# A change to a kernel

A Trainium2 kernel in raw Bass. Each change is traced through the code before it is run; then its result is given, and at the end why.

## The inputs

From the reference program:

~~~python
kernel_name = 'mk_xattn_ffn_d1_seqx_r4_f78b94'
~~~

The reference program's inputs, by name, type and shape:

~~~text
x: float32 [4, 512, 256]
ctx_1024: float32 [4, 1024, 256]
mask_BxS2_ik0: int32 [4, 1024]
L0_xattn_w_q: float32 [256, 256]
L0_xattn_w_k: float32 [256, 256]
L0_xattn_w_v: float32 [256, 256]
L0_xattn_w_o: float32 [256, 256]
L0_ffn_ln1_weight: float32 [256]
L0_ffn_ln1_bias: float32 [256]
L0_ffn_ln2_weight: float32 [256]
L0_ffn_ln2_bias: float32 [256]
L0_ffn_qkv_weight: float32 [384, 256]
L0_ffn_proj_weight: float32 [256, 256]
L0_ffn_router_weight: float32 [8, 256]
L0_ffn_moe_w1: float32 [8, 256, 512]
L0_ffn_moe_w2: float32 [8, 512, 256]
~~~

## The kernel

This version passes the check below. Parts that the changes do not touch are left out, as marked.

~~~python
import numpy as np
import concourse.bass as bass
from concourse import mybir
from contextlib import ExitStack
F32 = mybir.dt.float32
F32R = mybir.dt.float32r
BF16 = mybir.dt.bfloat16
I32 = mybir.dt.int32
ALU = mybir.AluOpType
ACT = mybir.ActivationFunctionType
AX = mybir.AxisListType
P = 128
B, SQ, SK, D = 4, 512, 1024, 256
H, DK = 16, 16
KC = D // P
QT, KT = SQ // P, SK // P
NT = B * QT
EPS = 1e-5
# ... lines 19 to 27 stand in the diff
assert sum(MASK_PARTS) == MASKED * DK ** 0.5
def attention_jobs():
    def proj(b):
        jobs = [("xT", b)] + [("q", b, j) for j in range(QT)] + [("trq", b)]
# ... lines 32 to 71 stand in the diff
    def sb(name, shape, dt):
        return ctx.enter_context(nc.sbuf_tensor(name, shape, dt))
    def sem(name):
        return ctx.enter_context(nc.semaphore(name))
# ... lines 76 to 90 stand in the diff
    std = sb("std", [P, NT], F32)
    rstd = sb("rstd", [P, NT], F32)
    xT_hi = sb("xT_hi", [P, KC, SQ], F32R)
    xT_lo = sb("xT_lo", [P, KC, SQ], F32R)
    craw = sb("craw", [P, KC, 512], F32)
    c_hi = sb("c_hi", [P, KC, SK], F32R)
    c_lo = sb("c_lo", [P, KC, SK], F32R)
    rope_b = sb("rope_b", [P, 2, D], F32)
# ... lines 99 to 143 stand in the diff
        b, r = divmod(tile, QT + KT)
        return index[("trq", b) if r < QT else ("trk", b, (r - QT) // 4)]
    def piece_job(j):
        return 3 * j[1] + (0 if j[0] == "trq" else 1 + j[2])
    def pieces_stored(last, i):
        return sum(t % 2 == i for t in range(last + 1))
# ... lines 150 to 231 stand in the diff
        for i in range(2):
            nc.gpsimd.memset(vaug[i][:, :, :, DK:DK + 1], 1.0).then_inc(values_prepared, 1)
# ... lines 234 to 268 stand in the diff
                return
            act.wait_ge(pe_done, n + 1)
            src = wide[n % 2]
            if kind == "kv":
                b, kt = j[1:]
                if kt == 0:
                    if b < 2:
                        act.wait_ge(values_prepared, 3)
                    else:
                        act.wait_ge(pv_done, 32 * (b - 1))
                nc.scalar.activation(vaug[b % 2][:, kt, :, 0:DK],
                                     src[:, 1, 0:D].rearrange("p (h d) -> p h d", h=H), ACT.Copy).then_inc(act_done, 1)
                return
            if kind in ("xT", "oT"):
                m = last_before(n, ("q", "oP"))
                if m >= 0:
                    act.wait_ge(pe_done, m + 1)
# ... lines 286 to 297 stand in the diff
            if quad >= 1:
                act.wait_ge(pe_done, index[("out", quad - 1)] + 1)
# ... lines 300 to 306 stand in the diff
                if n >= NP:
                    act.wait_ge(pv_done, (n - NP) // 4 + 1)
                nc.scalar.activation(probs[:, n % NP, :], narrow[n % 3][:, :], ACT.Exp, scale=DK ** -0.5).then_inc(exp_done, 1)
            if g % 8 == 0 and g > 0:
# ... lines 311 to 317 stand in the diff
    def _(dve):
        steps = [0]
        def step(ins):
            steps[0] += 1
            ins.then_inc(dve_step, 1)
# ... lines 323 to 366 stand in the diff
            if kind in ("xT", "oT"):
                nc.vector.tensor_tensor(xT_lo[:, :, :], slot[:, :, :], xT_hi[:, :, :].bitcast(F32), ALU.subtract).then_inc(dve_done, 1)
                if kind == "xT" and j[1] + 1 < B:
                    key_tables(j[1] + 1)
                if j == ("xT", 0):
                    normalise(1)
                elif kind == "oT" and j[1] + 2 < B:
                    normalise(j[1] + 2)
            elif kind in ("q", "kv"):
                r = tile_number(j)
                if r >= 2:
                    before_last = [m for m in range(n) if jobs[m][0] in ("q", "kv")][-2]
                    dve.wait_ge(pool_done, pool_count(before_last))
                    if r >= 8:
                        dve.wait_ge(pe_done, transposed_by(r - 8) + 1)
                if kind == "q":
                    c, s = cos[:, j[2], :], sin[:, j[2], :]
                else:
# ... lines 385 to 406 stand in the diff
                if b > 0 and first == 0:
                    dve.wait_ge(pe_done, index[("oT", b - 1)] + 1)
                if j[1] > 0:
                    dve.wait_ge(dve_done, index[("out", j[1] - 1)] + 1)
                o = slot[:, 0, :].rearrange("p (q h e) -> p q h e", q=QT, e=32)
                step(nc.vector.reciprocal(rec[:, :].rearrange("p (q h e) -> p q h e", q=QT, e=1), o[:, :, :, DK:DK + 1]))
                settle()
                nc.vector.tensor_tensor(attn[:, :, first:first + 64].rearrange("p q (h d) -> p q h d", d=DK), o[:, :, :, 0:DK],
                                        rec[:, :].rearrange("p (q h e) -> p q h e", q=QT, e=1).to_broadcast([P, QT, 4, DK]),
                                        ALU.mult).then_inc(dve_done, 1)
            elif kind == "oP":
# ... lines 418 to 430 stand in the diff
        pe.wait_ge(values_prepared, 3)
        def project(out, hi, lo, t, w, cols=slice(0, D)):
            for i, (a, c) in enumerate(((hi, w_hi[w]), (hi, w_lo[w]), (lo, w_hi[w]))):
                for k in range(KC):
                    last = nc.tensor.matmul(out, a[:, k, P * t:P * t + P], c[:, k, cols],
                                            start=(i, k) == (0, 0), stop=(i, k) == (2, KC - 1))
            return last
        def job(j):
            n, kind = index[j], j[0]
            slot = wide[n % 2]
            if n >= 2:
                pe.wait_ge(dve_done, n - 1)
                if jobs[n - 2][0] == "kv":
                    pe.wait_ge(act_done, act_count(n - 2))
            if kind == "xT":
                pe.wait_ge(xn_set, QT * (j[1] + 1))
                for k in range(KC):
                    for t in range(QT):
                        last = nc.tensor.transpose(slot[:, k, P * t:P * t + P], xn[:, t, P * k:P * k + P], ident[:, :])
            elif kind == "q":
                if j[2] == 0:
                    m = index[("xT", j[1])]
                    pe.wait_ge(dve_done, m + 1)
                    pe.wait_ge(w_split, 1)
                last = project(slot[:, 0, 0:D], xT_hi, xT_lo, j[2], "q")
            elif kind == "kv":
                if j[2] == 0:
                    pe.wait_ge(c_split, j[1] + 1)
                    pe.wait_ge(w_split, 3)
                project(slot[:, 0, 0:D], c_hi, c_lo, j[2], "k")
                last = project(slot[:, 1, 0:D], c_hi, c_lo, j[2], "v")
            elif kind in ("trq", "trk"):
                b = j[1]
                first = (QT + KT) * b + (0 if kind == "trq" else QT + 4 * j[2])
                pe.wait_ge(pool_done, pool_count(last_before(n, ("q", "kv"))))
                for k in range(KC):
# ... lines 467 to 473 stand in the diff
                    last = nc.tensor.matmul(slot[:, k, :], qst[u % 3][0:R_MAX, h, P * qt:P * qt + P],
                                            kst[u % 3][0:R_MAX, h, 512 * k:512 * k + 512], start=True, stop=True)
# ... lines 476 to 482 stand in the diff
                    last = nc.tensor.transpose(slot[:, 0, P * qt:P * qt + P], outT[:, P * qt:P * qt + P], ident[:, :])
            elif kind == "oT":
                pe.wait_ge(dve_done, index[("out", 4 * j[1] + 3)] + 1)
                for k in range(KC):
                    for t in range(QT):
                        last = nc.tensor.transpose(slot[:, k, P * t:P * t + P], attn[:, t, P * k:P * k + P], ident[:, :])
            elif kind == "oP":
                pe.wait_ge(dve_done, index[("oT", j[1])] + 1)
                pe.wait_ge(w_split, 4)
# ... lines 492 to 507 stand in the diff
            if g % 32 == 0:
                pe.wait_ge(act_done, act_count(index[("kv", b, KT - 1)]))
            if kt == 0 and g > 0:
                pe.wait_ge(outT_set, g // 8)
            for hq in range(4):
                h = 4 * (g // 8 % 4) + hq
                last = nc.tensor.matmul(values[32 * hq:32 * hq + DK + 1, :], vaug[b % 2][:, kt, h, :], probs[:, (4 * g + hq) % NP, :],
                                        start=kt == 0, stop=kt == KT - 1)
# ... lines 516 to 528 stand in the diff
FC = F // P
REP = H // EH
QKV = D + 2 * EH * DK
LEAST = -3.4028234663852886e38
def expert_weights(nc, ctx, io):
    def sb(name, shape, dt):
        return ctx.enter_context(nc.sbuf_tensor(name, shape, dt))
    class Weights:
# ... lines 537 to 543 left out
        step = ctx.enter_context(nc.semaphore("expert_step"))
    return Weights
def load_expert(sp, nc, W, io, e):
    if e > 0:
        sp.wait_ge(W.split, e)
    sp.dma_start(W.raw1[:, :, :], io["w1"][e].rearrange("(k p) f -> p k f", p=P)).then_inc(W.arrived, 16)
    sp.dma_start(W.raw2[:, :, :], io["w2"][e].rearrange("(k p) d -> p k d", p=P)).then_inc(W.arrived, 16)
# ... lines 551 to 558 left out
def attention_and_router(nc, ctx, io, xt, y2_hi, y2_lo, gates, W, wide, narrow, values):
    def sb(name, shape, dt):
        return ctx.enter_context(nc.sbuf_tensor(name, shape, dt))
    def sem(name):
        return ctx.enter_context(nc.semaphore(name))
    ident = sb("ident2", [P, P], F32)
    wraw = sb("wraw2", [P, KC, QKV], F32)
# ... lines 566 to 570 left out
    stats, mv = sb("stats2", [P, NT, 6], F32), sb("mv2", [P, NT, 2], F32)
    varc, std, rstd = sb("varc2", [P, NT], F32), sb("std2", [P, NT], F32), sb("rstd2", [P, NT], F32)
# ... lines 573 to 586 left out
    which = sb("which", [P, NT, 8], mybir.dt.uint32)
    chosen = sb("chosen", [P, NT, E_], F32)
    const_in, wraw_in, w_split = sem("const_in2"), sem("wraw_in2"), sem("w_split2")
    var_set, std_set = sem("var_set2"), sem("std_set2")
# ... lines 591 to 596 left out
    dve_step = sem("dve_step2")
    def turn_full(turn):
        return 2 * min(turn + 1, 4) + max(0, min(turn + 1 - 4, 4)) + 2 * max(0, turn + 1 - 8)
    block = ctx.enter_context(nc.Block())
# ... lines 601 to 603 left out
    def _(sp):
        sp.dma_start(ident[:, :], io["ident"]).then_inc(const_in, 16)
        sp.dma_start(lncol[:, :, :], io["lncol"]).then_inc(const_in, 16)
        sp.dma_start(iota[:, :], io["iota"]).then_inc(const_in, 16)
        for n, (name, raw, _, _) in enumerate(weights):
            if n > 0:
                sp.wait_ge(w_split, n)
            sp.dma_start(raw, io[name].rearrange("(k p) n -> p k n", p=P)).then_inc(wraw_in, 16)
        for e in range(2):
            load_expert(sp, nc, W, io, e)
    @block.gpsimd
    def _(pool):
        for e in range(2):
            split_expert(pool, nc, W, e)
        pool.wait_ge(x2_set, 1)
        nc.gpsimd.tensor_tensor(xt[:, :, :], xt[:, :, :], h0[:, :, :], ALU.add).then_inc(residual_set, 1)
# ... lines 620 to 655 left out
        steps = [0]
        def step(ins):
            steps[0] += 1
            ins.then_inc(dve_step, 1)
        def settle():
            dve.wait_ge(dve_step, steps[0])
        def statistics(k, src):
            for t in range(NT):
                step(nc.vector.bn_stats(stats[:, t, :], src[:, t, :]))
            settle()
            for t in range(NT):
                step(nc.vector.bn_aggr(mv[:, t, :], stats[:, t, :]))
            settle()
            nc.vector.tensor_scalar_add(varc[:, :], mv[:, :, 1], EPS).then_inc(var_set, 1)
            dve.wait_ge(std_set, k + 1)
            step(nc.vector.reciprocal(rstd[:, :], std[:, :]))
            settle()
# ... lines 673 to 688 left out
        for n, (_, raw, hi, lo) in enumerate(weights):
# ... lines 690 to 724 left out
        step(nc.vector.tensor_reduce(topv, by_head, axis=AX.X, op=ALU.max))
# ... lines 726 to 728 left out
        step(nc.vector.tensor_reduce(denv, by_head, axis=AX.X, op=ALU.add))
# ... lines 730 to 787 left out
        for i, dst in ((0, gates), (1, chosen)):
# ... lines 789 to 848 left out
def experts(nc, ctx, io, xt, y2_hi, y2_lo, gates, W, wide, narrow, values, out):
    def sb(name, shape, dt):
        return ctx.enter_context(nc.sbuf_tensor(name, shape, dt))
    def sem(name):
        return ctx.enter_context(nc.semaphore(name))
# ... lines 854 to 864 left out
    block = ctx.enter_context(nc.Block())
    @block.sync
    def _(sp):
        for e in range(2, E_):
            load_expert(sp, nc, W, io, e)
        for c in range(NCH):
            sp.wait_ge(summed, TC * (chunks - NCH + c + 1))
            sp.dma_start(out[CH * c:CH * c + CH, :].rearrange("(t p) d -> p t d", p=P), xt[:, TC * c:TC * c + TC, :]).then_inc(stored, 16)
        sp.wait_ge(stored, 16 * NCH)
    @block.gpsimd
    def _(pool):
        for e in range(2, E_):
            pool.wait_ge(down_ready, TC * NCH * (e - 1))
            split_expert(pool, nc, W, e)
    @block.scalar
    def _(act):
        for m in range(chunks):
            for f in range(FC):
                act.wait_ge(up_ready, FC * m + f + 1)
                if m >= 2:
                    act.wait_ge(parts_set, FC * (m - 2) + f + 1)
                nc.scalar.activation(hid[m % 2][:, f, :], up_banks[f], ACT.Gelu_apprx_tanh).then_inc(gelu_done, 1)
    @block.vector
    def _(dve):
        def split(m):
            i = m % 2
            if m >= 2:
                dve.wait_ge(down_ready, TC * (m - 1))
            for f in range(FC):
                dve.wait_ge(gelu_done, FC * m + f + 1)
                nc.vector.tensor_copy(hid_hi[i][:, f, :], hid[i][:, f, :]).then_inc(hi_set, 1)
            for f in range(FC):
                dve.wait_ge(hi_set, FC * m + f + 1)
                nc.vector.tensor_tensor(hid_lo[i][:, f, :], hid[i][:, f, :], hid_hi[i][:, f, :].bitcast(F32), ALU.subtract).then_inc(parts_set, 1)
        split(0)
        for m in range(chunks):
            if m + 1 < chunks:
                split(m + 1)
            e, c = divmod(m, NCH)
            for j in range(TC):
                t = TC * c + j
                dve.wait_ge(down_ready, TC * m + j + 1)
                if e > 0:
                    dve.wait_ge(summed, TC * (m - NCH) + j + 1)
                nc.vector.scalar_tensor_tensor(out=xt[:, t, :], in0=down_banks[j][:, 0:D], scalar=gates[:, t, e:e + 1],
                                               in1=xt[:, t, :], op0=ALU.mult, op1=ALU.add).then_inc(summed, 1)
    @block.tensor
    def _(pe):
        def up(m):
# ... lines 914 to 917 left out
            for f in range(FC):
# ... lines 919 to 921 left out
                for i, (w, y) in enumerate(((W.w1_hi, y2_hi), (W.w1_hi, y2_lo), (W.w1_lo, y2_hi))):
                    for k in range(KC):
                        last = nc.tensor.matmul(up_banks[f], w[e % 2][:, k, rows], y[:, k, cols], start=(i, k) == (0, 0), stop=(i, k) == (2, KC - 1))
                last.then_inc(up_ready, 1)
        def down(m):
            e, i = m // NCH, m % 2
            pe.wait_ge(parts_set, FC * (m + 1))
            for j in range(TC):
# ... lines 930 to 933 left out
                for h, w in ((hid_hi, W.w2_hi), (hid_hi, W.w2_lo), (hid_lo, W.w2_hi)):
                    for f in range(FC):
                        last = nc.tensor.matmul(down_banks[j][:, 0:D], h[i][:, f, toks], w[e % 2][:, f, :], start=n == 0, stop=n == 3 * FC - 1)
                        n += 1
                last.then_inc(down_ready, 1)
        up(0)
        for m in range(chunks):
            if m + 1 < chunks:
                up(m + 1)
            down(m)
def tables():
# ... lines 945 to 952 stand in the diff
def program(nc, io, out):
    with ExitStack() as ctx:
        xt = ctx.enter_context(nc.sbuf_tensor("xt", [P, NT, D], F32))
        wide = [ctx.enter_context(nc.psum_tensor(f"wide{i}", [P, 2, 512], F32)) for i in range(2)]
        narrow = [ctx.enter_context(nc.psum_tensor(f"narrow{i}", [P, 512], F32)) for i in range(3)]
        values = ctx.enter_context(nc.psum_tensor("values", [P, 512], F32))
        with ExitStack() as part:
            cross_attention(nc, part, io, xt, wide, narrow, values)
        y2_hi = ctx.enter_context(nc.sbuf_tensor("y2_hi", [P, KC, NT * P], F32R))
        y2_lo = ctx.enter_context(nc.sbuf_tensor("y2_lo", [P, KC, NT * P], F32R))
# ... lines 963 to 967 left out
            experts(nc, part, io, xt, y2_hi, y2_lo, gates, W, wide, narrow, values, out)
def kernel(**inputs):
    import concourse.bacc as _bacc
    from concourse.bass_utils import run_bass_kernel_spmd as _run
    a = {k: np.asarray(v) for k, v in inputs.items()}
    T = np.ascontiguousarray
    arrays = {
        "x": T(a["x"].reshape(B * SQ, D)),
# ... lines 976 to 982 stand in the diff
        "w1": T(a["L0_ffn_moe_w1"]),
        "w2": T(a["L0_ffn_moe_w2"]),
        "lncol": T(np.stack([a["L0_ffn_ln1_weight"], a["L0_ffn_ln1_bias"], a["L0_ffn_ln2_weight"],
                             a["L0_ffn_ln2_bias"]]).reshape(4, KC, P).transpose(2, 0, 1)),
        **tables(),
    }
    nc = _bacc.Bacc("TRN2", target_bir_lowering=False, num_devices=1)
    io = {n: nc.dram_tensor("in_" + n, v.shape, mybir.dt.from_np(v.dtype), kind="ExternalInput").ap() for n, v in arrays.items()}
# ... lines 991 to 994 left out
~~~

## The check

Each version is built for the chip and then run in the instruction-level simulator with its race detector on. The run must end, and the outputs must be finite and agree with the reference within bounds. A version can fail by a data race, a semaphore race, a deadlock, NaN or inf, wrong values, a read of memory that it has not written, or a refusal by the build. The simulator fills memory that was never written with NaN and refuses most reads of bytes that still belong to an earlier tile.

## Change 1, to the kernel above

~~~diff
--- before.py
+++ after.py
@@ -19,9 +19,11 @@
 MASKED = -10000.0
 HH = H // 2
 UNITS = 2 * B
-Q_PIECES = (0, 0, 1, 1, 0, 2)
-K_PIECES = (0, 1, 0, 1, 2, 0)
-R_MASK = len(Q_PIECES) * DK
+CD = D // HH
+QUADS = 2 * UNITS
+GROUPS = QUADS * KT
+PIECE_RUNS = ((0, 3), (1, 2), (2, 1))
+R_MASK = sum(n for _, n in PIECE_RUNS) * DK
 R_MAX = R_MASK + 2
 R_ALL = R_MAX + 3
 MASK_PARTS = (-39936.0, -64.0)
@@ -32,40 +34,33 @@
         for g in range(2):
             jobs += [("kv", b, g * 4 + j) for j in range(4)] + [("trk", b, g)]
         return jobs
-    def maxes(u):
-        return [("max", u, h, qt) for qt in range(QT) for h in range(HH)]
-    cost = {"xT": 1.2, "q": .85, "kv": 1.3, "trq": 1.2, "trk": 1.2, "max": 1.13, "mxt": .7,
-            "out": .8, "oT": 1.2, "oP": 2.6}
-    before = proj(0) + maxes(0) + [("mxt", 0)]
-    places = []
-    for u in range(UNITS):
-        b, c = divmod(u, 2)
-        work = []
-        if c == 0:
-            m = maxes(u + 1)
-            work = m[:16] + (proj(b + 1) if b + 1 < B else []) + m[16:] + [("mxt", u + 1)]
-        elif b + 1 < B:
-            work = maxes(u + 1) + [("mxt", u + 1)]
-        total, spent, i = sum(cost[j[0]] for j in work), 0.0, 0
-        for g in range(16):
-            now = []
-            G = 16 * u + g
-            if g % 8 == 1 and G > 8:
-                now.append(("out", G // 8 - 1))
-            if g == 3 and c == 0 and b > 0:
-                now.append(("oT", b - 1))
-            if g == 4 and c == 0 and b > 0:
-                now.append(("oP", b - 1))
-            while i < len(work) and spent < total * (g + 1) / 15.5:
-                now.append(work[i])
-                spent += cost[work[i][0]]
-                i += 1
-            places.append(now)
-        places[-1] += work[i:]
-    after = [("out", 2 * UNITS - 1), ("oT", B - 1), ("oP", B - 1)]
+    def maxes(quad):
+        return [("max", quad, h, qt) for h in range(4) for qt in range(QT)] + [("mxt", quad)]
+    cost = {"xT": 1.5, "q": .85, "kv": 1.4, "trq": 2., "trk": 2., "max": 1.13, "mxt": 2.}
+    before = proj(0) + maxes(0)
+    places = [[] for _ in range(GROUPS)]
+    for b in range(B):
+        work = maxes(4 * b + 1) + maxes(4 * b + 2)
+        if b + 1 < B:
+            work += proj(b + 1) + maxes(4 * b + 3) + maxes(4 * b + 4)
+        else:
+            work += maxes(4 * b + 3)
+        first = max(32 * b - LEAD, 0)
+        last = 32 * b + 32 - LEAD if b + 1 < B else GROUPS - 8 - LEAD
+        total, spent = sum(cost[j[0]] for j in work), 0.0
+        for j in work:
+            places[first + int(spent / total * (last - first))].append(j)
+            spent += cost[j[0]]
+    for quad in range(QUADS - 1):
+        places[8 * quad + 9].append(("out", quad))
+    for b in range(B - 1):
+        places[32 * b + 34].insert(0, ("oT", b))
+        places[32 * b + 35].insert(0, ("oP", b))
+    after = [("out", QUADS - 1), ("oT", B - 1), ("oP", B - 1)]
     jobs = before + [j for now in places for j in now] + after
     index = {j: n for n, j in enumerate(jobs)}
     return index, before, places, after
+LEAD = 4
 def cross_attention(nc, ctx, io, xt, wide, narrow, values):
     index, before, places, after = attention_jobs()
     jobs = sorted(index, key=index.get)
@@ -76,15 +71,14 @@
     ident = sb("ident", [P, P], F32)
     w_hi = {w: sb(f"w{w}_hi", [P, KC, D], F32R) for w in "qkvo"}
     w_lo = {w: sb(f"w{w}_lo", [P, KC, D], F32R) for w in "qkvo"}
-    cos = sb("cos", [P, KT, DK], F32)
-    sin = sb("sin", [P, KT, DK], F32)
+    cos = sb("cos", [P, KT, CD], F32)
+    sin = sb("sin", [P, KT, CD], F32)
     mcol_i = sb("mcol_i", [P, B * KT], I32)
     mcol = sb("mcol", [P, B * KT], F32)
-    kcos = sb("kcos", [P, 2, KT, DK], F32)
-    ksin = sb("ksin", [P, 2, KT, DK], F32)
+    kcos = sb("kcos", [P, 2, KT, CD], F32)
+    ksin = sb("ksin", [P, 2, KT, CD], F32)
     mcoef = sb("mcoef", [2 * B, 1], F32)
     mrow = sb("mrow", [2 * B, SK], BF16)
-    ones = sb("ones", [8, 512], BF16)
     stats = sb("stats", [P, NT, 6], F32)
     mv = sb("mv", [P, NT, 2], F32)
     varc = sb("varc", [P, NT], F32)
@@ -99,45 +93,48 @@
     roped = sb("roped", [P, 8, D], F32)
     pieces = sb("pieces", [P, 2, 3, KC, 512], BF16)
     rest = sb("rest", [P, KC, 512], F32)
-    wraw = rest[:, :, 0:D]
     qst = [sb(f"qst{i}", [R_ALL, HH, SQ], BF16) for i in range(3)]
     kst = [sb(f"kst{i}", [R_ALL, HH, SK], BF16) for i in range(3)]
-    mx = [sb(f"mx{i}", [P, QT * HH], F32) for i in range(2)]
-    mxp = sb("mxp", [HH, 3, SQ], BF16)
+    mx = [sb(f"mx{i}", [P, QT * 4], F32) for i in range(2)]
+    mxp = sb("mxp", [4, 3, SQ], BF16)
     vaug = [sb(f"vaug{i}", [P, KT, H, DK + 1], F32) for i in range(2)]
-    NP = 8
+    NP = 7
     probs = sb("probs", [P, NP, SQ], F32)
-    mrow_i = probs[0:2 * B, 0:2, :].rearrange("r a n -> r (a n)").bitcast(I32)
+    wraw = {w: probs[:, n, :].rearrange("p (k d) -> p k d", k=KC) for n, w in enumerate("qkvo")}
+    mrow_i = probs[0:2 * B, 4:6, :].rearrange("r a n -> r (a n)").bitcast(I32)
+    ones = probs[0:8, 6, 0:256].bitcast(BF16)
     outT = sb("outT", [P, SQ], F32)
     rec = sb("rec", [P, 16], F32)
     attn = sb("attn", [P, QT, D], F32)
     xn = attn
     aT_hi, aT_lo = xT_hi, xT_lo
-    q_dram = nc.dram_tensor("q_pieces", [B, KC, 3, P, SQ], BF16, kind="Internal").ap()
-    m_dram = nc.dram_tensor("m_pieces", [UNITS, HH, 3, SQ], BF16, kind="Internal").ap()
-    k_dram = nc.dram_tensor("k_pieces", [B, KC, 3, P, SK], BF16, kind="Internal").ap()
+    q_dram = nc.dram_tensor("q_pieces", [B, 3, KC, P, SQ], BF16, kind="Internal").ap()
+    m_dram = nc.dram_tensor("m_pieces", [QUADS, 4, 3, SQ], BF16, kind="Internal").ap()
+    k_dram = nc.dram_tensor("k_pieces", [B, 3, KC, P, SK], BF16, kind="Internal").ap()
     x_in = [sem(f"x_in{b}") for b in range(B)]
     w_in, tab_in, c_in = sem("w_in"), sem("tab_in"), sem("c_in")
     ones_set, ones_in = sem("ones_set"), sem("ones_in")
     stack_in = [sem(f"stack_in{i}") for i in range(3)]
     maxrow_in, maxrow_out = sem("maxrow_in"), sem("maxrow_out")
     pieces_out = [sem(f"pieces_out{i}") for i in range(2)]
-    w_split, c_split, mask_set = sem("w_split"), sem("c_split"), sem("mask_set")
+    w_split, c_high, c_split, mask_set = sem("w_split"), sem("c_high"), sem("c_split"), sem("mask_set")
     var_set, std_set, xn_set, values_prepared = sem("var_set"), sem("std_set"), sem("xn_set"), sem("values_prepared")
-    dve_step, pool_step = sem("dve_step"), sem("pool_step")
+    dve_step = sem("dve_step")
     pe_done, dve_done, act_done, pool_done = sem("pe_done"), sem("dve_done"), sem("act_done"), sem("pool_done")
     score_ready, exp_done, pv_done, outT_set = sem("score_ready"), sem("exp_done"), sem("pv_done"), sem("outT_set")
-    STACK = 16 * (len(Q_PIECES) + len(K_PIECES) + 1)
+    STACK = 16 * (2 * len(PIECE_RUNS) + 1)
     SPLIT = ("xT", "trq", "trk", "mxt", "oT")
     ACT_KINDS = SPLIT + ("kv",)
-    POOL_KINDS = ("q", "kv", "trq", "trk", "mxt")
-    PIECED = ("trq", "trk", "mxt")
+    POOL_KINDS = ("q", "kv", "trq", "trk")
+    PIECED = ("trq", "trk")
     def act_count(n):
         return sum(j[0] in ACT_KINDS for j in jobs[:n + 1])
     def pool_count(n):
         return sum(j[0] in POOL_KINDS for j in jobs[:n + 1])
     def last_before(n, kinds):
         return max((m for m in range(n) if jobs[m][0] in kinds), default=-1)
+    high_context = {("trk", b, 1): 2 * b + 2 for b in range(B - 1)}
+    high_context |= {("mxt", max(4 * b - 1, 0)): 2 * b + 3 for b in range(B - 1)}
     def tile_number(j):
         return j[1] * (QT + KT) + (j[2] if j[0] == "q" else QT + j[2])
     def transposed_by(tile):
@@ -150,82 +147,85 @@
     block = ctx.enter_context(nc.Block())
     @block.sync
     def _(sp):
-        for b in range(B):
+        def load_x(b):
             sp.dma_start(xt[:, QT * b:QT * b + QT, :],
                          io["x"][SQ * b:SQ * b + SQ, :].rearrange("(t p) d -> p t d", p=P)).then_inc(x_in[b], 16)
+        def load_context(i):
+            if i > 0:
+                sp.wait_ge(c_split, i)
+            sp.dma_start(craw[:, :, :], io["ctxT"][:, 512 * i:512 * i + 512].rearrange("(k p) t -> p k t", p=P)).then_inc(c_in, 16)
+        def load_stack(u):
+            b, c = divmod(u, 2)
+            if u >= 3:
+                sp.wait_ge(score_ready, 64 * (u - 2))
+            row = 0
+            for piece, n in PIECE_RUNS:
+                rows = slice(row, row + DK * n)
+                sp.dma_start(qst[u % 3][rows, :, :].rearrange("r h t -> r (h t)"),
+                             q_dram[b, piece, c].rearrange("(d h) t -> d (h t)", h=HH)
+                             .unsqueeze(0).to_broadcast([n, DK, HH * SQ])).then_inc(stack_in[u % 3], 16)
+                sp.dma_start(kst[u % 3][rows, :, :].rearrange("r h t -> r (h t)"),
+                             k_dram[b, 0:n, c].rearrange("a (d h) t -> a d (h t)", h=HH)).then_inc(stack_in[u % 3], 16)
+                row += DK * n
+            sp.dma_start(kst[u % 3][R_MASK:R_MAX, :, :],
+                         mrow[2 * b:2 * b + 2, :].unsqueeze(1).to_broadcast([2, HH, SK])).then_inc(stack_in[u % 3], 16)
+        def load_max_rows(quad):
+            u, h = quad // 2, 4 * (quad % 2)
+            sp.wait_ge(dve_done, index[("mxt", quad)] + 1)
+            sp.dma_start(m_dram[quad], mxp[:, :, :]).then_inc(maxrow_out, 16)
+            sp.wait_ge(maxrow_out, 16 * (quad + 1))
+            sp.dma_start(qst[u % 3][R_MAX:R_ALL, h:h + 4, :], m_dram[quad].rearrange("h a t -> a h t")).then_inc(maxrow_in, 16)
+        def store_pieces(j):
+            sp.wait_ge(pool_done, pool_count(index[j]))
+            dst = q_dram[j[1]] if j[0] == "trq" else k_dram[j[1]][:, :, :, 512 * j[2]:512 * j[2] + 512]
+            sp.dma_start(dst.rearrange("a c p t -> p (a c) t"),
+                         pieces[:, piece_job(j) % 2, :, :, :].rearrange("p a c t -> p (a c) t")).then_inc(pieces_out[piece_job(j) % 2], 16)
+        def stacks(b):
+            store_pieces(("trq", b))
+            store_pieces(("trk", b, 0))
+            store_pieces(("trk", b, 1))
+            for i in range(2):
+                sp.wait_ge(pieces_out[i], 16 * pieces_stored(3 * b + 2, i))
+            load_stack(2 * b)
+            load_stack(2 * b + 1)
+        load_x(0)
+        load_context(0)
         for dst, name in ((ident[:, :], "ident"), (mcol_i[:, :], "mask_col"), (mrow_i, "mask_row"), (mcoef[:, :], "mask_coef")):
             sp.dma_start(dst, io[name]).then_inc(tab_in, 16)
         sp.dma_start(cos[:, :, :], io["cos"]).then_inc(tab_in, 16)
         sp.dma_start(sin[:, :, :], io["sin"]).then_inc(tab_in, 16)
-        def load_context(i):
-            if i > 0:
-                sp.wait_ge(c_split, i)
-            sp.dma_start(craw[:, :, :], io["ctxT"][:, 512 * i:512 * i + 512].rearrange("(k p) t -> p k t", p=P)).then_inc(c_in, 16)
-        load_context(0)
-        sp.wait_ge(ones_set, 1)
+        for b in range(1, B):
+            load_x(b)
+        load_context(1)
+        load_context(2)
+        sp.wait_ge(ones_in, 6 * 16)
+        sp.wait_ge(mask_set, 1)
+        stacks(0)
+        load_max_rows(0)
+        load_context(3)
+        for b in range(B):
+            load_max_rows(4 * b + 1)
+            load_max_rows(4 * b + 2)
+            if b + 1 < B:
+                stacks(b + 1)
+                if b + 2 < B:
+                    load_context(2 * b + 4)
+                load_max_rows(4 * b + 3)
+                if b + 2 < B:
+                    load_context(2 * b + 5)
+                load_max_rows(4 * b + 4)
+        load_max_rows(QUADS - 1)
+    @block.gpsimd
+    def _(pool):
+        nc.gpsimd.memset(ones[:, :], 1.0).then_inc(ones_set, 1)
         for i in range(3):
             for st, n in ((qst[i], HH), (kst[i], 2 * HH)):
-                sp.dma_start(st[R_MASK:R_ALL, :, :].rearrange("r h (a n) -> r (h a) n", n=512),
-                             ones[0:R_ALL - R_MASK, :].unsqueeze(1).to_broadcast([R_ALL - R_MASK, n, 512])).then_inc(ones_in, 16)
-        sp.wait_ge(ones_in, 6 * 16)
-        sp.wait_ge(mask_set, 1)
-        def load_stack(u):
-            b, c = divmod(u, 2)
-            if u >= 3:
-                sp.wait_ge(score_ready, 64 * (u - 2))
-            for g in range(len(Q_PIECES)):
-                rows = slice(DK * g, DK * g + DK)
-                sp.dma_start(qst[u % 3][rows, :, :],
-                             q_dram[b, c, Q_PIECES[g]].rearrange("(h d) t -> d h t", h=HH)).then_inc(stack_in[u % 3], 16)
-                sp.dma_start(kst[u % 3][rows, :, :],
-                             k_dram[b, c, K_PIECES[g]].rearrange("(h d) t -> d h t", h=HH)).then_inc(stack_in[u % 3], 16)
-            sp.dma_start(kst[u % 3][R_MASK:R_MAX, :, :],
-                         mrow[2 * b:2 * b + 2, :].unsqueeze(1).to_broadcast([2, HH, SK])).then_inc(stack_in[u % 3], 16)
-        def load_max_rows(u):
-            sp.wait_ge(pool_done, pool_count(index[("mxt", u)]))
-            sp.dma_start(m_dram[u], mxp[:, :, :]).then_inc(maxrow_out, 16)
-            sp.wait_ge(maxrow_out, 16 * (u + 1))
-            sp.dma_start(qst[u % 3][R_MAX:R_ALL, :, :], m_dram[u].rearrange("h a t -> a h t")).then_inc(maxrow_in, 16)
-        def store_pieces(j):
-            sp.wait_ge(pool_done, pool_count(index[j]))
-            for c in range(KC):
-                if j[0] == "trq":
-                    dst = q_dram[j[1], c]
-                else:
-                    dst = k_dram[j[1], c][:, :, 512 * j[2]:512 * j[2] + 512]
-                sp.dma_start(dst.rearrange("a p t -> p a t"), pieces[:, piece_job(j) % 2, :, c, :]).then_inc(pieces_out[piece_job(j) % 2], 16)
-        load_context(1)
-        for b in range(B):
-            store_pieces(("trq", b))
-            store_pieces(("trk", b, 0))
-            if b + 1 < B:
-                load_context(2 * b + 2)
-            store_pieces(("trk", b, 1))
-            if b + 1 < B:
-                load_context(2 * b + 3)
-            for i in range(2):
-                sp.wait_ge(pieces_out[i], 32 * pieces_stored(3 * b + 2, i))
-            load_stack(2 * b)
-            if b > 0:
-                load_max_rows(2 * b - 1)
-            load_stack(2 * b + 1)
-            load_max_rows(2 * b)
-        load_max_rows(UNITS - 1)
-    @block.gpsimd
-    def _(pool):
-        steps = [0]
-        def step(ins):
-            steps[0] += 1
-            ins.then_inc(pool_step, 1)
-            pool.wait_ge(pool_step, steps[0])
-        nc.gpsimd.memset(ones[:, :], 1.0).then_inc(ones_set, 1)
+                pool.wait_ge(ones_set, 1)
+                pool.dma_start(st[R_MASK:R_ALL, :, :].rearrange("r h (a n) -> r (h a) n", n=512),
+                               ones[0:R_ALL - R_MASK, :].unsqueeze(1).to_broadcast([R_ALL - R_MASK, n, 512])).then_inc(ones_in, 16)
         def split_context(i):
-            b, g = divmod(i, 2)
-            part = slice(512 * g, 512 * g + 512)
-            pool.wait_ge(c_in, 16 * (i + 1))
-            if b > 0:
-                pool.wait_ge(pe_done, index[("kv", b - 1, 4 * g + 3)] + 1)
-            step(nc.gpsimd.tensor_copy(c_hi[:, :, part], craw[:, :, :]))
+            part = slice(512 * (i % 2), 512 * (i % 2) + 512)
+            pool.wait_ge(c_high, i + 1)
             nc.gpsimd.tensor_tensor(c_lo[:, :, part], craw[:, :, :], c_hi[:, :, part].bitcast(F32), ALU.subtract).then_inc(c_split, 1)
         split_context(0)
         split_context(1)
@@ -234,35 +234,27 @@
         def job(j):
             n, kind = index[j], j[0]
             if kind not in POOL_KINDS:
+                if j in high_context:
+                    split_context(high_context[j])
                 return
             pool.wait_ge(dve_done, n + 1)
             if kind in ("q", "kv"):
                 r = tile_number(j)
                 nc.gpsimd.tensor_tensor(roped[:, r % 8, :], roped[:, r % 8, :], rope_b[:, r % 2, :], ALU.add).then_inc(pool_done, 1)
                 return
-            if kind == "mxt":
-                mid, low, r1 = mxp[:, 1, :], mxp[:, 2, :], rest[0:HH, 0, :]
-            else:
-                i = piece_job(j) % 2
-                mid, low, r1 = pieces[:, i, 1, :, :], pieces[:, i, 2, :, :], rest[:, :, :]
-            step(nc.gpsimd.tensor_copy(mid, r1))
-            nc.gpsimd.tensor_tensor(low, r1, mid, ALU.subtract).then_inc(pool_done, 1)
-            if kind == "trk" and j[1] + 1 < B:
-                split_context(2 * (j[1] + 1) + j[2])
-        for j in before:
+            i = piece_job(j) % 2
+            nc.gpsimd.tensor_tensor(pieces[:, i, 2, :, :], rest[:, :, :], pieces[:, i, 1, :, :], ALU.subtract).then_inc(pool_done, 1)
+            if j in high_context:
+                split_context(high_context[j])
+        for j in jobs:
             job(j)
-        for g in range(16 * UNITS):
-            for j in places[g]:
-                job(j)
     @block.scalar
     def _(act):
-        for n, w in enumerate("qkvo"):
-            if n >= 1:
-                act.wait_ge(w_split, n)
-            act.dma_start(wraw, io["w" + w].rearrange("(k p) n -> p k n", p=P)).then_inc(w_in, 16)
-            if n == 0:
-                act.wait_ge(var_set, 1)
-                nc.scalar.activation(std[:, :], varc[:, :], ACT.Sqrt).then_inc(std_set, 1)
+        for w in "qkvo":
+            act.dma_start(wraw[w], io["w" + w].rearrange("(k p) n -> p k n", p=P)).then_inc(w_in, 16)
+        for i, tiles in enumerate((slice(0, QT), slice(QT, NT))):
+            act.wait_ge(var_set, i + 1)
+            nc.scalar.activation(std[:, tiles], varc[:, tiles], ACT.Sqrt).then_inc(std_set, 1)
         def job(j):
             n, kind = index[j], j[0]
             if kind not in ACT_KINDS:
@@ -286,12 +278,12 @@
                 dst, src = xT_hi[:, :, :], src[:, :, :]
             elif kind in ("trq", "trk"):
                 if piece_job(j) >= 2:
-                    act.wait_ge(pieces_out[piece_job(j) % 2], 32 * (piece_job(j) // 2))
+                    act.wait_ge(pieces_out[piece_job(j) % 2], 16 * (piece_job(j) // 2))
                 dst, src = pieces[:, piece_job(j) % 2, 0, :, :], src[:, :, :]
             else:
                 if j[1] > 0:
                     act.wait_ge(maxrow_out, 16 * j[1])
-                dst, src = mxp[:, 0, :], src[0:HH, 0, :]
+                dst, src = mxp[:, 0, :], src[0:4, 0, :]
             nc.scalar.activation(dst, src, ACT.Copy).then_inc(act_done, 1)
         def take_out(quad):
             act.wait_ge(pv_done, 8 * (quad + 1))
@@ -300,7 +292,7 @@
             nc.scalar.activation(outT[:, :], values[:, :], ACT.Copy).then_inc(outT_set, 1)
         for j in before:
             job(j)
-        for g in range(16 * UNITS):
+        for g in range(GROUPS):
             for hq in range(4):
                 n = 4 * g + hq
                 act.wait_ge(score_ready, n + 1)
@@ -311,7 +303,7 @@
                 take_out(g // 8 - 1)
             for j in places[g]:
                 job(j)
-        take_out(2 * UNITS - 1)
+        take_out(QUADS - 1)
         for j in after:
             job(j)
     @block.vector
@@ -323,44 +315,63 @@
         def settle():
             dve.wait_ge(dve_step, steps[0])
         nc.vector.memset(values[:, :], 0.0).then_inc(values_prepared, 1)
-        for b in range(B):
-            dve.wait_ge(x_in[b], 16)
-            for t in range(QT * b, QT * b + QT):
-                step(nc.vector.bn_stats(stats[:, t, :], xt[:, t, :]))
-        settle()
-        for t in range(NT):
-            step(nc.vector.bn_aggr(mv[:, t, :], stats[:, t, :]))
-        settle()
-        nc.vector.tensor_scalar_add(varc[:, :], mv[:, :, 1], EPS).then_inc(var_set, 1)
-        for n, w in enumerate("qkvo"):
-            dve.wait_ge(w_in, 16 * (n + 1))
-            step(nc.vector.tensor_copy(w_hi[w][:, :, :], wraw))
+        def statistics(batches):
+            for b in batches:
+                dve.wait_ge(x_in[b], 16)
+                for t in range(QT * b, QT * b + QT):
+                    step(nc.vector.bn_stats(stats[:, t, :], xt[:, t, :]))
             settle()
-            nc.vector.tensor_tensor(w_lo[w][:, :, :], wraw, w_hi[w][:, :, :].bitcast(F32), ALU.subtract).then_inc(w_split, 1)
-        dve.wait_ge(tab_in, 96)
-        step(nc.vector.tensor_scalar(mcol[:, :], mcol_i[:, :], 0.0, None, ALU.not_equal))
-        nc.vector.tensor_scalar(mrow[:, :], mrow_i, 0.0, mcoef[:, 0:1], ALU.is_equal, ALU.mult).then_inc(mask_set, 1)
-        settle()
+            tiles = slice(QT * batches[0], QT * batches[-1] + QT)
+            for t in range(tiles.start, tiles.stop):
+                step(nc.vector.bn_aggr(mv[:, t, :], stats[:, t, :]))
+            settle()
+            nc.vector.tensor_scalar_add(varc[:, tiles], mv[:, tiles, 1], EPS).then_inc(var_set, 1)
+        def deviations(i, tiles):
+            dve.wait_ge(std_set, i + 1)
+            step(nc.vector.reciprocal(rstd[:, tiles], std[:, tiles]))
+            settle()
+        def split_weight(w):
+            step(nc.vector.tensor_copy(w_hi[w][:, :, :], wraw[w]))
+            settle()
+            nc.vector.tensor_tensor(w_lo[w][:, :, :], wraw[w], w_hi[w][:, :, :].bitcast(F32), ALU.subtract).then_inc(w_split, 1)
         def key_tables(b):
             for out, table in ((kcos, cos), (ksin, sin)):
                 step(nc.vector.tensor_tensor(out[:, b % 2, :, :], table[:, :, :],
-                                             mcol[:, KT * b:KT * b + KT].unsqueeze(2).to_broadcast([P, KT, DK]), ALU.mult))
-        key_tables(0)
-        dve.wait_ge(std_set, 1)
-        step(nc.vector.reciprocal(rstd[:, :], std[:, :]))
-        settle()
+                                             mcol[:, KT * b:KT * b + KT].unsqueeze(2).to_broadcast([P, KT, CD]), ALU.mult))
         def normalise(b):
             for t in range(QT):
                 nc.vector.tensor_scalar(xn[:, t, :], xt[:, QT * b + t, :], mv[:, QT * b + t, 0:1],
                                         rstd[:, QT * b + t:QT * b + t + 1], ALU.subtract, ALU.mult).then_inc(xn_set, 1)
+        def high_part(i):
+            b, g = divmod(i, 2)
+            dve.wait_ge(c_in, 16 * (i + 1))
+            if b > 0:
+                dve.wait_ge(pe_done, index[("kv", b - 1, 4 * g + 3)] + 1)
+            nc.vector.tensor_copy(c_hi[:, :, 512 * g:512 * g + 512], craw[:, :, :]).then_inc(c_high, 1)
+        statistics([0])
+        dve.wait_ge(w_in, 64)
+        split_weight("q")
+        deviations(0, slice(0, QT))
         normalise(0)
+        high_part(0)
+        split_weight("k")
+        split_weight("v")
+        statistics(list(range(1, B)))
+        dve.wait_ge(tab_in, 96)
+        step(nc.vector.tensor_scalar(mcol[:, :], mcol_i[:, :], 0.0, None, ALU.not_equal))
+        nc.vector.tensor_scalar(mrow[:, :], mrow_i, 0.0, mcoef[:, 0:1], ALU.is_equal, ALU.mult).then_inc(mask_set, 1)
+        high_part(1)
+        settle()
+        key_tables(0)
+        split_weight("o")
+        deviations(1, slice(QT, NT))
         def job(j):
             n, kind = index[j], j[0]
             slot = wide[n % 2]
             dve.wait_ge(pe_done, n + 1)
             if kind in SPLIT:
                 dve.wait_ge(act_done, act_count(n))
-            if kind in PIECED:
+            if kind in PIECED or kind == "mxt":
                 m = last_before(n, PIECED)
                 if m >= 0:
                     dve.wait_ge(pool_done, pool_count(m))
@@ -385,22 +396,30 @@
                     c, s = kcos[:, j[1] % 2, j[2], :], ksin[:, j[1] % 2, j[2], :]
                     if j[2] == 0:
                         settle()
-                a = roped[:, r % 8, :].rearrange("p (h d) -> p h d", h=H)
-                rot = rope_b[:, r % 2, :].rearrange("p (h i two) -> p h i two", h=H, two=2)
-                swapped = slot[:, 0, 0:D].rearrange("p (h i two) -> p h i two", h=H, two=2)[:, :, :, ::-1]
-                nc.vector.tensor_tensor(a, slot[:, 0, 0:D].rearrange("p (h d) -> p h d", h=H),
-                                        c.unsqueeze(1).to_broadcast([P, H, DK]), ALU.mult)
+                a = roped[:, r % 8, :].rearrange("p (d h) -> p d h", h=HH)
+                rot = rope_b[:, r % 2, :].rearrange("p (i two h) -> p i two h", two=2, h=HH)
+                swapped = slot[:, 0, 0:D].rearrange("p (i two h) -> p i two h", two=2, h=HH)[:, :, ::-1, :]
+                nc.vector.tensor_tensor(a, slot[:, 0, 0:D].rearrange("p (d h) -> p d h", h=HH),
+                                        c.unsqueeze(2).to_broadcast([P, CD, HH]), ALU.mult)
                 nc.vector.tensor_tensor(rot, swapped, s.rearrange("p (i two) -> p i two", two=2)
-                                        .unsqueeze(1).to_broadcast([P, H, DK // 2, 2]), ALU.mult).then_inc(dve_done, 1)
+                                        .unsqueeze(3).to_broadcast([P, CD // 2, 2, HH]), ALU.mult).then_inc(dve_done, 1)
             elif kind in ("trq", "trk"):
-                nc.vector.tensor_tensor(rest[:, :, :], slot[:, :, :], pieces[:, piece_job(j) % 2, 0, :, :], ALU.subtract).then_inc(dve_done, 1)
+                part = pieces[:, piece_job(j) % 2, :, :, :]
+                step(nc.vector.tensor_tensor(rest[:, :, :], slot[:, :, :], part[:, 0, :, :], ALU.subtract))
+                settle()
+                nc.vector.tensor_copy(part[:, 1, :, :], rest[:, :, :]).then_inc(dve_done, 1)
             elif kind == "mxt":
-                nc.vector.tensor_tensor(rest[0:HH, 0, :], slot[0:HH, 0, :], mxp[:, 0, :], ALU.subtract).then_inc(dve_done, 1)
+                left = rest[0:4, 0, :]
+                step(nc.vector.tensor_tensor(left, slot[0:4, 0, :], mxp[:, 0, :], ALU.subtract))
+                settle()
+                step(nc.vector.tensor_copy(mxp[:, 1, :], left))
+                settle()
+                nc.vector.tensor_tensor(mxp[:, 2, :], left, mxp[:, 1, :], ALU.subtract).then_inc(dve_done, 1)
             elif kind == "max":
-                u, h, qt = j[1:]
-                if u >= 2 and h == 0 and qt == 0:
-                    dve.wait_ge(pe_done, index[("mxt", u - 2)] + 1)
-                nc.vector.tensor_reduce(mx[u % 2][:, HH * qt + h:HH * qt + h + 1], slot[:, :, :], axis=AX.XY, op=ALU.max,
+                quad, h, qt = j[1:]
+                if quad >= 2 and h == 0 and qt == 0:
+                    dve.wait_ge(pe_done, index[("mxt", quad - 2)] + 1)
+                nc.vector.tensor_reduce(mx[quad % 2][:, 4 * qt + h:4 * qt + h + 1], slot[:, :, :], axis=AX.XY, op=ALU.max,
                                         negate=True).then_inc(dve_done, 1)
             elif kind == "out":
                 b, first = j[1] // 4, 64 * (j[1] % 4)
@@ -418,13 +437,10 @@
                 b = j[1]
                 xb = xt[:, QT * b:QT * b + QT, :]
                 nc.vector.tensor_tensor(xb, slot[:, :, :].rearrange("p k (t d) -> p (k t) d", d=D), xb, ALU.add).then_inc(dve_done, 1)
-        for j in before:
+        for j in jobs:
             job(j)
-        for g in range(16 * UNITS):
-            for j in places[g]:
-                job(j)
-        for j in after:
-            job(j)
+            if j in high_context:
+                high_part(high_context[j])
     @block.tensor
     def _(pe):
         pe.wait_ge(tab_in, 96)
@@ -467,7 +483,8 @@
                     for t in range(4):
                         last = nc.tensor.transpose(slot[:, k, P * t:P * t + P], roped[:, (first + t) % 8, P * k:P * k + P], ident[:, :])
             elif kind == "max":
-                u, h, qt = j[1:]
+                quad, h, qt = j[1:]
+                u, h = quad // 2, 4 * (quad % 2) + h
                 if h == 0 and qt == 0:
                     pe.wait_ge(stack_in[u % 3], STACK * (u // 3 + 1))
                 for k in range(2):
@@ -476,7 +493,7 @@
             elif kind == "mxt":
                 pe.wait_ge(dve_done, n)
                 for qt in range(QT):
-                    last = nc.tensor.transpose(slot[0:HH, 0, P * qt:P * qt + P], mx[j[1] % 2][:, HH * qt:HH * qt + HH], ident[:, :])
+                    last = nc.tensor.transpose(slot[0:4, 0, P * qt:P * qt + P], mx[j[1] % 2][:, 4 * qt:4 * qt + 4], ident[:, :])
             elif kind == "out":
                 pe.wait_ge(outT_set, j[1] + 1)
                 for qt in range(QT):
@@ -492,16 +509,15 @@
                 for t in range(QT):
                     last = project(slot[:, t // 2, D * (t % 2):D * (t % 2) + D], aT_hi, aT_lo, t, "o")
             last.then_inc(pe_done, 1)
-        def scores(g):
-            u, quad, kt = g // 16, g // 8 % 2, g % 8
-            if g % 16 == 0:
-                pe.wait_ge(maxrow_in, 16 * (u + 1))
-            for hq in range(4):
-                n, h = 4 * g + hq, 4 * quad + hq
-                if n >= 3:
-                    pe.wait_ge(exp_done, n - 2)
-                nc.tensor.matmul(narrow[n % 3][:, :], kst[u % 3][0:R_ALL, h, P * kt:P * kt + P],
-                                 qst[u % 3][0:R_ALL, h, :], start=True, stop=True).then_inc(score_ready, 1)
+        def score(g, hq):
+            u, quad, kt = g // 16, g // 8, g % 8
+            n, h = 4 * g + hq, 4 * (quad % 2) + hq
+            if kt == 0 and hq == 0:
+                pe.wait_ge(maxrow_in, 16 * (quad + 1))
+            if n >= 3:
+                pe.wait_ge(exp_done, n - 2)
+            nc.tensor.matmul(narrow[n % 3][:, :], kst[u % 3][0:R_ALL, h, P * kt:P * kt + P],
+                             qst[u % 3][0:R_ALL, h, :], start=True, stop=True).then_inc(score_ready, 1)
         def weigh(g):
             b, kt = g // 32, g % 8
             pe.wait_ge(exp_done, 4 * g + 4)
@@ -516,13 +532,21 @@
             last.then_inc(pv_done, 1)
         for j in before:
             job(j)
-        for g in range(16 * UNITS):
-            scores(g)
+        for g in range(GROUPS):
+            now = places[g]
+            score(g, 0)
+            score(g, 1)
+            for j in now[0:1]:
+                job(j)
+            score(g, 2)
             if g >= 1:
                 weigh(g - 1)
-            for j in places[g]:
+            for j in now[1:2]:
                 job(j)
-        weigh(16 * UNITS - 1)
+            score(g, 3)
+            for j in now[2:]:
+                job(j)
+        weigh(GROUPS - 1)
         for j in after:
             job(j)
 E_, F, EH = 8, 512, 4
@@ -945,8 +969,7 @@
     inv = 1.0 / np.float32(10000.0) ** (np.arange(0, DK, 2, dtype=np.float32) / DK)
     ang = np.repeat(np.arange(SK, dtype=np.float32)[:, None] * inv.astype(np.float32)[None, :], 2, axis=-1)
     sign = np.where(np.arange(DK) % 2 == 0, -1.0, 1.0).astype(np.float32)
-    c = np.cos(ang).reshape(KT, P, DK).transpose(1, 0, 2)
-    s = (np.sin(ang) * sign).reshape(KT, P, DK).transpose(1, 0, 2)
+    c, s = (np.tile(v, (1, CD // DK)).reshape(KT, P, CD).transpose(1, 0, 2) for v in (np.cos(ang), np.sin(ang) * sign))
     return {"cos": np.ascontiguousarray(c), "sin": np.ascontiguousarray(s), "ident": np.eye(P, dtype=np.float32),
             "iota": np.tile(np.arange(E_, dtype=np.float32), (P, 1)),
             "mask_coef": np.tile(np.array(MASK_PARTS, np.float32), B)[:, None]}
@@ -976,7 +999,8 @@
         "ctxT": T(a["ctx_1024"].reshape(B * SK, D).T),
         "mask_col": T(a["mask_BxS2_ik0"].reshape(B * KT, P).T),
         "mask_row": T(np.repeat(a["mask_BxS2_ik0"], 2, axis=0)),
-        **{"w" + w: T(a["L0_xattn_w_" + w].T) for w in "qkvo"},
+        **{"w" + w: T(a["L0_xattn_w_" + w].reshape(2, HH, DK, D).transpose(3, 0, 2, 1).reshape(D, D)) for w in "qk"},
+        **{"w" + w: T(a["L0_xattn_w_" + w].T) for w in "vo"},
         "wqkv": T(a["L0_ffn_qkv_weight"].T),
         "wproj": T(a["L0_ffn_proj_weight"].T),
         "router": T(a["L0_ffn_router_weight"].T),
~~~

### Trace

1. Hunks in order.
- Constants: `CD = 256//8 = 32`, `QUADS = 16`, `GROUPS = 128`, piece runs, `R_MASK` = 96, `R_ALL` = 101.
- `attention_jobs`: maxima per quad, a new spread of jobs over `places`, fixed places for out, oT and oP.
- Buffers: wider tables, `mx`/`mxp` for 4 heads, `NP = 7`, and `wraw`, `mrow_i` and `ones` inside `probs`.
- DRAM layouts, `c_high`, `STACK`, `POOL_KINDS`, `high_context`.
- SP: loads, stacks, max rows per quad, one store per piece job.
- Pool: ones DMAs, only low parts.
- Act: four weight DMAs, two Sqrt, new counts.
- DVE: start in two parts, `high_part`, new rope layout, three-step mxt.
- PE: quad indices, scores interleaved with jobs and `weigh`.
- Host: tables and wq/wk permuted.

2. Space in `cross_attention`, bytes per partition. ident 512, weights 16384, cos/sin 2048, mask columns 256, kcos/ksin 4096, mcoef 4, mrow 2048, statistics 704, xT 8192, craw 4096, c_hi/lo 16384, rope_b 2048, roped 8192, pieces 12288, rest 4096, qst 24576, kst 49152, mx 128, mxp 3072, vaug 17408, probs 14336, outT 2048, rec 64, attn 4096, xt 16384. The sum is 212612. The Trainium skill's SBUF page gives about 208 KiB usable, 212992. The old sum was 212740, so the new one is smaller and fits.

3. `probs` aliases. Slots 0 to 3 hold weights, 4 and 5 the mask row, 6 the ones. Could Exp overwrite one too soon? The first Exp needs a score, which needs `maxrow_in` 16. SP issues that DMA after `ones_in` 96, `mask_set` 1 and `dve_done` of ("mxt",0), and DVE issues that job after `split_weight("o")`. The first Exp follows all of these reads.

4. Ring of seven. Exp n waits `pv_done >= (n-7)//4+1`. For `score(g,2)`, Exp 4g-1 is needed, which wants `pv_done` g-1, given by `weigh(g-2)` in the previous trip. For `score(g+1,2)`, Exp 4g+3 wants g, given by `weigh(g-1)` in trip g. No cycle here.

5. Context halves. c_high order is 0, 1, then 2 after ("trk",0,1), 3 after mxt 0, 4 after ("trk",1,1), 5 after mxt 3, 6 after ("trk",2,1), 7 after mxt 7. SP issues loads in that order. Could `high_part(6)` hang? It needs `load_context(6)`, after `load_stack(5)`, which waits `score_ready` 192, the end of group 47. In batch loop b=1 the total cost is 4*20.08 + 22.1 = 102.42, and ("trk",2,1) lands at 28 + int(60.26/102.42*32) = 46. Two more jobs, both in place 47, need DVE only up to that trk; `score(47,3)` comes after `now[1:2]`, so it is issued and DVE is released.

6. Stacks. Seven DMAs give `STACK` = 112. Runs (0,3), (1,2), (2,1) pair q0 with k0, k1, k2, q1 with k0, k1, and q2 with k0, as before. The feature order (c, d, h) of the host permutation matches `"p (d h) -> p d h"` and the `"(d h) t -> d (h t)"` loads. Piece stores wait 16 per store with no second store in flight on one semaphore. The destination has 16n rows and the source is `[n, DK, ...]`; element counts agree, and the printed lines do not show how the builder compares the shapes.

7. `maxrow_in` is shared by all quads. Can quad q+1's DMA be in flight when PE waits for q? mxt 5 is at 28+5 = 33, after score(32). mxt 6 has 38.16 spent: 28 + int(11.92) = 39, before `score(40,0)` waits for 96. SP has no wait on `maxrow_in` for the rows of quad 5 before it issues those of quad 6. The Trainium skill's DMA page says two DMAs in flight on one semaphore can let such a wait pass early. The same holds for mxt 10 at 71 against group 72. In the modelled run, the quad 5 rows have about six groups to land, so this is a possible semaphore race, not a certain one.

8. `xn = attn`. Batch 1 is put into `attn` by `normalise(1)` after ("xT",0), and PE reads it in ("xT",1). Who else writes `attn` in between? The "out" job writes `attn[:, :, first:first + 64]`, and its oT wait applies only for `b > 0`. So ("xT",1) must come before ("out",0).

9. Places for b=0: `first` = 0, `last` = 28. Before ("xT",1) stand maxes(1) and maxes(2), 40.16 of cost. 40.16/102.42*28 = 10.979, so ("xT",1) goes to place 10. `places[8 * quad + 9].append(("out", quad))` with quad 0 puts ("out",0) in place 9. In the old list, unit 0 placed xT after 16 maxima, 18.08 of 55.46, at g = 5, before the out at g = 9. The order is now reversed.

10. Is the clobber ordered? Place 10 holds the last max of quad 2 (37.03 gives 10.12), mxt 2 (38.16 gives 10.43), then xT(1). With ("out",0) at index n, xT(1) is n+3, and PE waits `dve_done >= n+2`, which includes the out write. There is no race: PE always transposes an `attn` whose columns 0:64 hold batch 0's attention output of heads 0 to 3 instead of normalised x of batch 1. All values are finite. `xn_set` 8 was satisfied earlier and does not protect the bytes.

11. Later batches. oT(0) is at 34 and is followed by `normalise(2)`; ("xT",2) is at 28 + int(12.55) = 40, before ("out",4) at 41. oT(1) is at 66, xT(3) at 72, out(8) at 73. These hold; only batch 1 is hit.

12. Effect: a quarter of the input features of every batch 1 query is wrong, so q, the softmax weights, the residual and expert routing downstream all change.

13. Weighing. The overwrite of `xn` by ("out",0) is certain on every schedule and ordered, giving wrong finite values. The `maxrow_in` sharing is a possible earlier report, if the detector counts it. The forecast is wrong values.

Verdict before the run: it gives wrong values (chance of passing: 4 in 100).

### Result

The version failed with a semaphore race.

~~~text
SemaphoreRace: SP (I-147) increments semaphore 112:maxrow_in from 96 to 112 and is not ordered after PE (I-4671)'s wait for it >= 96, which can be met by SP (I-143) (incremented it to 96) and also by this update: on hardware the wait may pass after either.
~~~

## Trying a fix

Step 7 found this: `maxrow_in` reaching 96 is quad 5's rows, 112 quad 6's; SP's I-147 is ordered neither after PE's I-4671 nor after I-143. SP must await earlier rows. Steps 8 to 10 show a second fault, ("out",0) before ("xT",1), mended here too.

~~~diff
--- before.py
+++ after.py
@@ -53,5 +53,5 @@
             spent += cost[j[0]]
     for quad in range(QUADS - 1):
-        places[8 * quad + 9].append(("out", quad))
+        places[8 * quad + (9 if quad > 0 else 10)].append(("out", quad))
     for b in range(B - 1):
         places[32 * b + 34].insert(0, ("oT", b))
@@ -175,4 +175,6 @@
             sp.dma_start(m_dram[quad], mxp[:, :, :]).then_inc(maxrow_out, 16)
             sp.wait_ge(maxrow_out, 16 * (quad + 1))
+            if quad > 0:
+                sp.wait_ge(maxrow_in, 16 * quad)
             sp.dma_start(qst[u % 3][R_MAX:R_ALL, h:h + 4, :], m_dram[quad].rearrange("h a t -> a h t")).then_inc(maxrow_in, 16)
         def store_pieces(j):
~~~

Each row DMA now follows the full count of its predecessors, so its increment is ordered after those PE counts. The new wait needs only DMAs already issued and closes no cycle. Appended to place 10, ("out",0) follows ("xT",1), so `attn` keeps batch 1's normalised x until PE reads it; `take_out(1)` at group 16 still finds that job done. No space is added. Ordering after group 40 remains the chief risk. Chance of passing: 86 in 100.

The patched version passed the check.

The run confirms that the two hunks together pass; the patched version was not run on a chip. The added wait cures the race, since each increment now follows those that the earlier waits count. It holds SP's later commands until the previous rows land. Moving ("out",0) follows from steps 8 to 10, but no run tested that hunk alone.

## Why change 1 failed

An increment that a wait did not count is safe when ordered after the wait, or after the increments that it counted; slack in time is neither. In the older kernel `("mxt", u + 1)` ended the work of unit u, after that unit's wait. By the Trainium skill's DMA page, a wait on a semaphore that two DMAs in flight share can pass early. The rows of quad 5 have about six groups in which to land, but SP has no wait on `maxrow_in` for them before it issues those of quad 6.

The trace in hindsight. Step 7 found the exact pair, with the right place 39 and the right group 40. The mistake was to call it "a possible semaphore race, not a certain one" because of landing time, and step 13 then ranked it below the overwrite with "if the detector counts it". That assumed the detector weighs timing. It asks whether the increment is ordered after the wait or after the increments that the wait counted. Step 7 had already denied the second, and place 39 before group 40 denies the first. The race report thus comes before any comparison of outputs.

Steps 8 to 10 recount correctly the overwrite of `xn`. Wrong values from it are likely, but no run shows them. The patched version does not have this fault, because ("out", 0) is appended to place 10 after ("xT", 1).

To carry over. When a change adds or moves transfers on one cumulative semaphore, or moves the waits for it, check for each wait that every increment it does not count is ordered after that wait, or after the increments that it counts. If it is ordered after neither, and no earlier wait shows that it has landed, count the semaphore race as certain under the detector, whatever the time between them.
